# Ordering of the shared stream, staging and output buffers between the attention phase, the FFN quantiser and the final layernorm

A Trainium2 kernel in raw Bass for eight cores, reviewed for correctness before it was run.

## The reference

~~~python
import numpy as np
import jax
import jax.numpy as jnp
def _softmax(x, axis=-1):
    return jax.nn.softmax(x, axis=axis)
def _gelu(x):
    return jax.nn.gelu(x, approximate=True)
def _silu(x):
    return jax.nn.silu(x)
def _sigmoid(x):
    return jax.nn.sigmoid(x)
def _layernorm(x, axis=-1, eps=1e-5):
    m = jnp.mean(x, axis=axis, keepdims=True)
    v = jnp.var(x, axis=axis, keepdims=True)
    return (x - m) / jnp.sqrt(v + eps)
def _scatter_add(tgt, idx, src, axis=0):
    return tgt.at[idx].add(src)
def _segment_sum(src, seg, n):
    return jax.ops.segment_sum(src, seg, n)
kernel_name = 'mk_seq_postln_d1_jaxref_2048_dc5923'
def setup_inputs(seed: int = 0):
    np.random.seed(seed)
    _w = jnp.asarray
    def _L0_attn_setup():
        import jax, jax.numpy as jnp
        import numpy as np
        B, S, H, NH, D = (2, 4096, 2048, 16, 128)
        CHUNK = 64
        def _deltanet_scan(q, k, u):
            b, h, s, d = q.shape
            n = s // CHUNK
            def to_chunks(x):
                return x.reshape(b, h, n, CHUNK, d).transpose(2, 0, 1, 3, 4)
            qc, kc, uc = (to_chunks(q), to_chunks(k), to_chunks(u))
            mask = jnp.tril(jnp.ones((CHUNK, CHUNK), dtype=bool))
            def step(state, inp):
                qq, kk, uu = inp
                att = jnp.einsum('bhid,bhjd->bhij', qq, kk)
                att = jnp.where(mask, att, 0.0)
                o = jnp.einsum('bhij,bhjd->bhid', att, uu) + jnp.einsum('bhde,bhie->bhid', state, qq)
                new_state = state + jnp.einsum('bhid,bhie->bhde', uu, kk)
                return (new_state, o)
            state0 = jnp.zeros((b, h, d, d), q.dtype)
            final_state, outs = jax.lax.scan(step, state0, (qc, kc, uc))
            out = outs.transpose(1, 2, 0, 3, 4).reshape(b, h, s, d)
            return (out, final_state)
        def _reference_tuple_inner(hidden_states, Wq, Wk, Wv, Wb, Wo):
            b, s, _ = hidden_states.shape
            def heads(x):
                return x.reshape(b, s, NH, D).transpose(0, 2, 1, 3)
            q = heads(hidden_states @ Wq)
            k = heads(hidden_states @ Wk)
            v = heads(hidden_states @ Wv)
            beta = jax.nn.sigmoid(heads(hidden_states @ Wb))
            attn, final_state = _deltanet_scan(q, k, beta * v)
            attn = attn.transpose(0, 2, 1, 3).reshape(b, s, NH * D)
            return (attn @ Wo, final_state)
        key = jax.random.key(seed)
        ks = jax.random.split(key, 6)
        sc = 1.0 / np.sqrt(H).astype(np.float32)
        return {'hidden_states': jax.random.normal(ks[0], (B, S, H), jnp.float32), 'Wq': jax.random.normal(ks[1], (H, NH * D), jnp.float32) * sc, 'Wk': jax.random.normal(ks[2], (H, NH * D), jnp.float32) * sc, 'Wv': jax.random.normal(ks[3], (H, NH * D), jnp.float32) * sc, 'Wb': jax.random.normal(ks[4], (H, NH * D), jnp.float32) * sc, 'Wo': jax.random.normal(ks[5], (NH * D, H), jnp.float32) * sc}
    _L0_attn_in = _L0_attn_setup()
    def _L0_ffn_setup():
        import jax, jax.numpy as jnp
        import numpy as np
        EPS = 1e-08
        def rms_norm(x, eps=EPS):
            mean = jnp.mean(x, axis=-1, keepdims=True)
            var = jnp.var(x, axis=-1, keepdims=True)
            return (x - mean) / jnp.sqrt(var + eps)
        def activation_quant(x):
            s = 127.0 / jnp.max(jnp.abs(x), axis=-1, keepdims=True)
            return jnp.clip(jnp.round(s * x), -128, 127) / s
        def ternary_matmul(x, w):
            return jnp.matmul(x, jnp.sign(w).T)
        key = jax.random.key(seed)
        k0, k1, k2, k3 = jax.random.split(key, 4)
        B, S, D, H = (4, 2048, 2048, 8192)
        x = jax.random.normal(k0, (B, S, D), dtype=jnp.float32)
        W_g = jax.random.normal(k1, (H, D), dtype=jnp.float32) * 0.01
        W_u = jax.random.normal(k2, (H, D), dtype=jnp.float32) * 0.01
        W_d = jax.random.normal(k3, (D, H), dtype=jnp.float32) * 0.01
        return {'x': x, 'W_g': W_g, 'W_u': W_u, 'W_d': W_d}
    _L0_ffn_in = _L0_ffn_setup()
    _d = {
        "L0_attn_hidden_states": _L0_attn_in["hidden_states"],
        "L0_attn_Wq": _L0_attn_in["Wq"],
        "L0_attn_Wk": _L0_attn_in["Wk"],
        "L0_attn_Wv": _L0_attn_in["Wv"],
        "L0_attn_Wb": _L0_attn_in["Wb"],
        "L0_attn_Wo": _L0_attn_in["Wo"],
        "L0_ffn_W_g": _L0_ffn_in["W_g"],
        "L0_ffn_W_u": _L0_ffn_in["W_u"],
        "L0_ffn_W_d": _L0_ffn_in["W_d"],
    }
    _x0 = _d["L0_attn_hidden_states"]
    _d["L0_attn_hidden_states"] = jax.random.normal(jax.random.fold_in(jax.random.key(seed), 1), (8, 2048, 2048), dtype=_x0.dtype)
    del _x0
    return _d
def reference(L0_attn_hidden_states, L0_attn_Wq, L0_attn_Wk, L0_attn_Wv, L0_attn_Wb, L0_attn_Wo, L0_ffn_W_g, L0_ffn_W_u, L0_ffn_W_d):
    def _L0_attn_ref(hidden_states, Wq, Wk, Wv, Wb, Wo):
        import jax, jax.numpy as jnp
        import numpy as np
        B, S, H, NH, D = (2, 4096, 2048, 16, 128)
        CHUNK = 64
        def _deltanet_scan(q, k, u):
            b, h, s, d = q.shape
            n = s // CHUNK
            def to_chunks(x):
                return x.reshape(b, h, n, CHUNK, d).transpose(2, 0, 1, 3, 4)
            qc, kc, uc = (to_chunks(q), to_chunks(k), to_chunks(u))
            mask = jnp.tril(jnp.ones((CHUNK, CHUNK), dtype=bool))
            def step(state, inp):
                qq, kk, uu = inp
                att = jnp.einsum('bhid,bhjd->bhij', qq, kk)
                att = jnp.where(mask, att, 0.0)
                o = jnp.einsum('bhij,bhjd->bhid', att, uu) + jnp.einsum('bhde,bhie->bhid', state, qq)
                new_state = state + jnp.einsum('bhid,bhie->bhde', uu, kk)
                return (new_state, o)
            state0 = jnp.zeros((b, h, d, d), q.dtype)
            final_state, outs = jax.lax.scan(step, state0, (qc, kc, uc))
            out = outs.transpose(1, 2, 0, 3, 4).reshape(b, h, s, d)
            return (out, final_state)
        def _reference_tuple_inner(hidden_states, Wq, Wk, Wv, Wb, Wo):
            b, s, _ = hidden_states.shape
            def heads(x):
                return x.reshape(b, s, NH, D).transpose(0, 2, 1, 3)
            q = heads(hidden_states @ Wq)
            k = heads(hidden_states @ Wk)
            v = heads(hidden_states @ Wv)
            beta = jax.nn.sigmoid(heads(hidden_states @ Wb))
            attn, final_state = _deltanet_scan(q, k, beta * v)
            attn = attn.transpose(0, 2, 1, 3).reshape(b, s, NH * D)
            return (attn @ Wo, final_state)
        return _reference_tuple_inner(hidden_states, Wq, Wk, Wv, Wb, Wo)[0]
    def _L0_ffn_ref(x, W_g, W_u, W_d):
        import jax, jax.numpy as jnp
        import numpy as np
        EPS = 1e-08
        def rms_norm(x, eps=EPS):
            mean = jnp.mean(x, axis=-1, keepdims=True)
            var = jnp.var(x, axis=-1, keepdims=True)
            return (x - mean) / jnp.sqrt(var + eps)
        def activation_quant(x):
            s = 127.0 / jnp.max(jnp.abs(x), axis=-1, keepdims=True)
            return jnp.clip(jnp.round(s * x), -128, 127) / s
        def ternary_matmul(x, w):
            return jnp.matmul(x, jnp.sign(w).T)
        xq = activation_quant(rms_norm(x))
        g = jax.nn.silu(ternary_matmul(xq, W_g))
        u = ternary_matmul(xq, W_u)
        p = g * u
        return ternary_matmul(p, W_d)
    x = L0_attn_hidden_states
    x = _layernorm(x + _L0_attn_ref(x, L0_attn_Wq, L0_attn_Wk, L0_attn_Wv, L0_attn_Wb, L0_attn_Wo), axis=-1)
    x = _layernorm(x + _L0_ffn_ref(x, L0_ffn_W_g, L0_ffn_W_u, L0_ffn_W_d), axis=-1)
    return x
~~~

## The kernel before

This version failed with a data race:

~~~text
RaceCondition: Single-core race (core 0)
WRITE(ph3b) without proper synchronization with prior op WRITE(ph3b) that updates stream_in3 to 16, but this WRITE only waited on stream_in3 >= 0. The prior op is SDMA packets on SWDGE queue 0 (qPoolDynamic) engines 0,1,2,3,4,5,6,7,8,9,10,11,12,13,14,15 (#272 on engine 0).
Prior Instruction I-33937 :  PL DMACopy out=[dt.bfloat16@ph3b_set+6144:[[8192, 128], [1, 2048]]] in=[dt.bfloat16@sstream_set+786432:[[2048, 128], [1, 2048]]] queue=qPoolDynamic mode=Copy oob_is_err=True cce_op=AluOpType.bypass single_packet=False ant_dge_precooked=False  update:S[stream_in3]+=16
Current Instruction I-3618 : ACT Activation out=[dt.bfloat16@ph3b_set+6144:[[8192, 128], [1, 2048]]] in=[dt.float32@tmpf_set:[[2048, 128], [1, 2048]], dt.float32@stats_set+64:[[96, 128], [1, 1]], dt.float32@stats_set+62:[[96, 128], [1, 1]], 0] func=ActivationFunctionType.Identity  update:S[ln1_applied]++1
~~~

~~~python
import contextlib
import numpy as np
import concourse.bass as bass
import concourse.mybir as mybir
from concourse.bass_utils import run_bass_kernel_spmd
F32 = mybir.dt.float32
BF16 = mybir.dt.bfloat16
AF = mybir.ActivationFunctionType
ALU = mybir.AluOpType
AX = mybir.AxisListType
S = 2048
D = 2048
NH = 16
FH = 8192
CH = 64
TA = 512
TF = 512
NTA = S // TA
NTF = S // TF
NTB = TA // 128
NDC = D // 128
NFC = FH // 128
CPT = TA // CH
NCHUNK = S // CH
LN_EPS = 1e-5
RMS_EPS = 1e-8
WNAMES = ("wq", "wk", "wb", "wv", "wo")
PUMPS = (10, 10, 10, 10, 8, 8)
NSTRIP = 192
SS = 4096
AT = (6144, 6656)
ST0 = 6144
def build():
    nc = bass.Bass("TRN2", target_bir_lowering=False)
    x_h = nc.dram_tensor("x", [S, D], F32, kind="ExternalInput").ap()
    w_h = {nm: nc.dram_tensor(nm, [D, D], F32, kind="ExternalInput").ap()
           for nm in WNAMES}
    wgt_h = nc.dram_tensor("wgt", [D, FH], F32, kind="ExternalInput").ap()
    wut_h = nc.dram_tensor("wut", [D, FH], F32, kind="ExternalInput").ap()
    wdt_h = nc.dram_tensor("wdt", [FH, D], F32, kind="ExternalInput").ap()
    xt_h = nc.dram_tensor("xt", [D, S], F32, kind="ExternalInput").ap()
    mask_h = nc.dram_tensor("maskb", [128, 512], F32, kind="ExternalInput").ap()
    y_h = nc.dram_tensor("y", [S, D], F32, kind="ExternalOutput").ap()
    swx = {nm: nc.dram_tensor("s" + nm, [D, D], BF16, kind="Internal").ap()
           for nm in WNAMES}
    swgT = nc.dram_tensor("swgT", [D, FH], BF16, kind="Internal").ap()
    swuT = nc.dram_tensor("swuT", [D, FH], BF16, kind="Internal").ap()
    swdT = nc.dram_tensor("swdT", [FH, D], BF16, kind="Internal").ap()
    sq = nc.dram_tensor("sq", [TA, D], BF16, kind="Internal").ap()
    sk = nc.dram_tensor("sk", [TA, D], BF16, kind="Internal").ap()
    sstream = nc.dram_tensor("sstream", [S, D], BF16, kind="Internal").ap()
    sxq = nc.dram_tensor("sxq", [S, D], BF16, kind="Internal").ap()
    stack = contextlib.ExitStack()
    with stack:
        def sb(name, shape, dt, **kw):
            return stack.enter_context(nc.sbuf_tensor(name, shape, dt, **kw))
        def sem(name):
            return stack.enter_context(nc.semaphore(name))
        ph1 = [sb(f"ph1_{i}", [128, 8192], BF16, is_transpose_dest=True)
               for i in range(4)]
        ph2 = [sb(f"ph2_{i}", [128, 16384], BF16) for i in range(2)]
        ph3a = sb("ph3a", [128, 8192], BF16, is_transpose_dest=True)
        ph3b = sb("ph3b", [128, 8192], BF16)
        state_sb = sb("state_sb", [128, NH * 128], BF16)
        lnin = sb("lnin", [128, D], F32)
        outst = sb("outst", [128, D], F32)
        tmpf = sb("tmpf", [128, D], F32)
        maskb = sb("mask_sb", [128, 512], F32)
        stats = sb("stats", [128, 96], F32)
        wdb = [sb(f"wdb_{i}", [128, 512], BF16, is_transpose_dest=True)
               for i in range(4)]
        pb = [stack.enter_context(nc.psum_tensor(f"pb{i}", [128, 512], F32))
              for i in range(8)]
        x_fm, q_fm, k_fm, k_tok = ph1
        u_tok = ph3a
        xq_fm = ph3a
        stgb = ph3b[:, ST0:ST0 + 2048]
        eps_ln = stats[:, 88:89]
        eps_rms = stats[:, 89:90]
        s_mask = sem("mask_in")
        s_cast = {nm: sem("cast_" + nm) for nm in WNAMES}
        s_xfm = sem("xfm_in")
        s_strip_in = [sem(f"strip_in{i}") for i in range(2)]
        s_strip_out = [sem(f"strip_out{i}") for i in range(2)]
        s_half = [sem(f"half_in{i}") for i in range(2)]
        s_qspill = [sem(f"q_spill{i}") for i in range(4)]
        s_kspill = sem("k_spill")
        s_qtr = sem("q_transposed")
        s_ktr = sem("k_transposed")
        s_xld = [sem(f"x_in{i}") for i in range(2)]
        s_stg = sem("stream_out")
        s_qld = sem("quant_in")
        s_qwr = sem("quant_out")
        s_xqtr = sem("xq_transposed")
        s_strm = [sem(f"stream_in{i}") for i in range(4)]
        s_span_s = [sem(f"span_sync{i}") for i in range(2)]
        s_span_a = [sem(f"span_act{i}") for i in range(2)]
        s_wd = [sem(f"wd_in{i}") for i in range(4)]
        s_y = [sem(f"y_out{i}") for i in range(2)]
        t_proj = sem("proj_mm")
        t_att = sem("att_mm")
        t_o = sem("o_mm")
        t_state = sem("state_mm")
        t_wo = sem("wo_mm")
        t_gu = sem("gu_mm")
        t_wd = sem("wd_mm")
        v_eps = sem("eps_set")
        v_q = sem("q_evac")
        v_k = sem("k_evac")
        v_u = sem("u_evac")
        v_mask = sem("att_masked")
        v_o = sem("o_evac")
        v_state = sem("state_evac")
        v_wo = sem("wo_added")
        v_var1 = sem("ln1_var")
        v_nmi1 = sem("ln1_nmi")
        v_varq = sem("quant_var")
        v_nmiq = sem("quant_nmi")
        v_qs = sem("quant_scaled")
        v_xq = sem("quant_done")
        v_p = sem("p_done")
        v_wd = sem("wd_added")
        v_var2 = sem("ln2_var")
        v_nmi2 = sem("ln2_nmi")
        a_sign = sem("strip_signed")
        a_beta = sem("beta_done")
        a_sd1 = sem("ln1_sd")
        a_ap1 = sem("ln1_applied")
        a_sdq = sem("quant_sd")
        a_rm = sem("quant_normed")
        a_abs = sem("quant_abs")
        a_silu = sem("silu_done")
        a_sd2 = sem("ln2_sd")
        a_ap2 = sem("ln2_applied")
        strips = []
        for w_hh, s_hh, nrow in ((wgt_h, swgT, D), (wut_h, swuT, D),
                                 (wdt_h, swdT, FH)):
            for r in range(nrow // 128):
                for c in range((FH if nrow == D else D) // 2048):
                    rows = slice(r * 128, (r + 1) * 128)
                    cols = slice(c * 2048, (c + 1) * 2048)
                    strips.append((w_hh[rows, cols], s_hh[rows, cols]))
        def strip_range(t, j):
            a = t * sum(PUMPS) + sum(PUMPS[:j])
            return range(min(a, NSTRIP), min(a + PUMPS[j], NSTRIP))
        GROUPS = [(half, fgl, tb) for half in range(2) for fgl in range(2)
                  for tb in range(NTB)]
        def n_group(t, half, fgl, tb):
            return t * 16 + half * 8 + fgl * 4 + tb + 1
        def n_proj(t, widx, half, fgl, tb):
            return t * 64 + widx * 16 + half * 8 + fgl * 4 + tb + 1
        def n_half(t, widx):
            return t * 5 + widx + 1
        def span_use(f, is_u, sidx):
            return f * 8 + is_u * 4 + sidx // 2 + 1
        def p_sl(fc):
            return ph2[fc // 32][:, (fc % 32) * 512:(fc % 32 + 1) * 512]
        def stream_sl(tb):
            return ph3b[:, tb * 2048:(tb + 1) * 2048]
        def span_piece(par, dc):
            dst = ph1[par * 2 + dc // 8]
            return dst[:, (dc % 8) * 1024:(dc % 8 + 1) * 1024]
        def span_src(w_s, sidx, dc):
            return w_s[dc * 128:(dc + 1) * 128, sidx * 1024:(sidx + 1) * 1024]
        def gpsimd_program(e):
            for nm in WNAMES:
                e.dma_start(swx[nm][:, :], w_h[nm][:, :]).then_inc(s_cast[nm], 16)
            def load_xfm(t):
                for dc in range(NDC):
                    e.dma_start(
                        x_fm[:, dc * 512:(dc + 1) * 512],
                        xt_h[dc * 128:(dc + 1) * 128, t * TA:(t + 1) * TA],
                    ).then_inc(s_xfm, 16)
            def strip_loads(t, j):
                for i in strip_range(t, j):
                    if i >= 2:
                        e.wait_ge(s_strip_out[i % 2], 16 * (i // 2))
                    e.dma_start(ph3b[:, (i % 2) * 2048:(i % 2 + 1) * 2048],
                                strips[i][0]).then_inc(s_strip_in[i % 2], 16)
            def quant_io(f, tb):
                n = f * 4 + tb
                row = f * TF + tb * 128
                e.wait_ge(s_stg, 64 * (f + 1))
                if n:
                    e.wait_ge(s_qwr, 16 * n)
                if f >= 2 and tb == 0:
                    e.wait_ge(s_y[0], 32 * (f - 1))
                e.dma_start(outst[:, :], sstream[row:row + 128, :]).then_inc(s_qld, 16)
                e.wait_ge(v_xq, n + 1)
                e.dma_start(sxq[row:row + 128, :], outst[:, :]).then_inc(s_qwr, 16)
            load_xfm(0)
            for t in range(NTA):
                if t >= 2:
                    quant_io(0, (t - 2) * 2)
                    quant_io(0, (t - 2) * 2 + 1)
                for j in range(4):
                    strip_loads(t, j)
                if t + 1 < NTA:
                    e.wait_ge(t_proj, 64 * (t + 1))
                    load_xfm(t + 1)
                strip_loads(t, 4)
                strip_loads(t, 5)
            for f in range(NTF):
                for tb in range(NTB):
                    e.wait_ge(s_stg, 64 * (f + 1))
                    if f == 0:
                        for i in range(2):
                            e.wait_ge(s_strip_out[i], 16 * (NSTRIP // 2))
                        for j in range(4):
                            e.wait_ge(s_qspill[j], 64 * NTA)
                        e.wait_ge(t_wo, 16 * NTA)
                    else:
                        e.wait_ge(v_wd, 16 * f)
                        e.wait_ge(a_ap2, 4 * f)
                    row = f * TF + tb * 128
                    e.dma_start(stream_sl(tb), sstream[row:row + 128, :]).then_inc(s_strm[tb], 16)
                if f + 1 < NTF:
                    for tb in range(NTB):
                        quant_io(f + 1, tb)
        def sync_program(e):
            e.dma_start(maskb[:, :], mask_h[:, :]).then_inc(s_mask, 16)
            for t in range(NTA):
                for j in range(4):
                    e.wait_ge(s_qspill[j], 64 * (t + 1))
                if t:
                    e.wait_ge(t_wo, 16 * t)
                for h in range(NH):
                    e.dma_start(q_fm[:, h * 512:(h + 1) * 512],
                                sq[:, h * 128:(h + 1) * 128],
                                transpose=True).then_inc(s_qtr, 16)
                e.wait_ge(s_kspill, 256 * (t + 1))
                if t:
                    e.wait_ge(t_state, 32 * t)
                for h in range(NH):
                    e.dma_start(k_fm[:, h * 512:(h + 1) * 512],
                                sk[:, h * 128:(h + 1) * 128],
                                transpose=True).then_inc(s_ktr, 16)
            def load_xq(f):
                e.wait_ge(s_qwr, 64 * (f + 1))
                if f == 0:
                    e.wait_ge(t_wo, 16 * NTA)
                e.wait_ge(v_xq, 4 * (f + 1))
                for dc in range(NDC):
                    e.dma_start(xq_fm[:, dc * 512:(dc + 1) * 512],
                                sxq[f * TF:(f + 1) * TF, dc * 128:(dc + 1) * 128],
                                transpose=True).then_inc(s_xqtr, 16)
            def load_span(f, is_u, sidx):
                par = sidx % 2
                use = span_use(f, is_u, sidx)
                if use > 1:
                    e.wait_ge(t_gu, f * 128 + is_u * 64 + (sidx - 1) * 8)
                else:
                    e.wait_ge(s_stg, 64 * NTA)
                    for i in range(2):
                        e.wait_ge(s_strip_out[i], 16 * (NSTRIP // 2))
                if sidx < 2 and is_u:
                    e.wait_ge(a_silu, 64 * (f + 1))
                if sidx < 2 and not is_u and f:
                    e.wait_ge(t_gu, 128 * f)
                for dc in range(0, NDC, 2):
                    e.dma_start(span_piece(par, dc),
                                span_src(swuT if is_u else swgT, sidx, dc),
                                ).then_inc(s_span_s[par], 16)
            load_xq(0)
            for f in range(NTF):
                for is_u in range(2):
                    for sidx in range(8):
                        if f and not is_u and sidx < 2:
                            continue
                        load_span(f, is_u, sidx)
                for dg in range(4):
                    for fc in range(0, NFC, 2):
                        m = (f * 4 + dg) * 64 + fc
                        if m >= 4:
                            e.wait_ge(t_wd, m - 3)
                        e.dma_start(wdb[fc % 4][:, :],
                                    swdT[fc * 128:(fc + 1) * 128, dg * 512:(dg + 1) * 512],
                                    ).then_inc(s_wd[fc % 4], 16)
                if f + 1 < NTF:
                    load_xq(f + 1)
                    load_span(f + 1, 0, 0)
                    load_span(f + 1, 0, 1)
            for i in range(2):
                e.wait_ge(s_y[i], 32 * NTF)
        def scalar_program(e):
            def load_half(t, widx, half):
                if t >= NTA:
                    return
                if widx >= 1:
                    e.wait_ge(t_proj, n_proj(t, widx - 1, half, 1, NTB - 1))
                elif t:
                    e.wait_ge(t_wo, 16 * t)
                e.wait_ge(s_cast[WNAMES[widx]], 16)
                for g in range(4):
                    o3 = ph2[half][:, g * 4096:(g + 1) * 4096].rearrange(
                        "p (a c) -> p a c", a=4)
                    i3 = swx[WNAMES[widx]][g * 512:(g + 1) * 512,
                                           half * 1024:(half + 1) * 1024]
                    i3t = i3.rearrange("(a q) c -> a q c", a=4).transpose([1, 0, 2])
                    e.dma_start(o3, i3t).then_inc(s_half[half], 16)
            def strip_signs(t, j):
                for i in strip_range(t, j):
                    buf = ph3b[:, (i % 2) * 2048:(i % 2 + 1) * 2048]
                    e.wait_ge(s_strip_in[i % 2], 16 * (i // 2 + 1))
                    e.sign(buf, buf).then_inc(a_sign, 1)
                    e.wait_ge(a_sign, i + 1)
                    e.dma_start(strips[i][1], buf).then_inc(s_strip_out[i % 2], 16)
            def quant(f, tb):
                n = f * 4 + tb
                e.wait_ge(v_eps, 1)
                e.wait_ge(v_varq, n + 1)
                e.activation(stats[:, 29:30], stats[:, 25:26], AF.Sqrt,
                             bias=eps_rms).then_inc(a_sdq, 1)
                e.wait_ge(v_nmiq, n + 1)
                e.activation(lnin[:, :], outst[:, :], AF.Identity,
                             bias=stats[:, 28:29],
                             scale=stats[:, 26:27]).then_inc(a_rm, 1)
                e.wait_ge(v_qs, n + 1)
                e.sign(lnin[:, :], outst[:, :])
                e.activation(tmpf[:, :], outst[:, :], AF.Abs).then_inc(a_abs, 1)
            def load_span(f, is_u, sidx):
                par = sidx % 2
                use = span_use(f, is_u, sidx)
                if use > 1:
                    e.wait_ge(t_gu, f * 128 + is_u * 64 + (sidx - 1) * 8)
                else:
                    e.wait_ge(s_stg, 64 * NTA)
                    e.wait_ge(s_kspill, 256 * NTA)
                    for i in range(2):
                        e.wait_ge(s_strip_out[i], 16 * (NSTRIP // 2))
                if sidx < 2 and is_u:
                    e.wait_ge(a_silu, 64 * (f + 1))
                if sidx < 2 and not is_u and f:
                    e.wait_ge(t_gu, 128 * f)
                for dc in range(1, NDC, 2):
                    e.dma_start(span_piece(par, dc),
                                span_src(swuT if is_u else swgT, sidx, dc),
                                ).then_inc(s_span_a[par], 16)
            load_half(0, 0, 0)
            load_half(0, 0, 1)
            for t in range(NTA):
                for half, fgl, tb in GROUPS:
                    fg = half * 2 + fgl
                    e.wait_ge(v_q, n_group(t, half, fgl, tb))
                    if t:
                        e.wait_ge(s_qtr, 256 * t)
                    e.dma_start(sq[tb * 128:(tb + 1) * 128, fg * 512:(fg + 1) * 512],
                                ph3b[:, SS + fg * 512:SS + (fg + 1) * 512],
                                ).then_inc(s_qspill[fg], 16)
                    if fgl == 1 and tb == NTB - 1:
                        load_half(t, 1, half)
                if t >= 2:
                    quant(0, (t - 2) * 2)
                    quant(0, (t - 2) * 2 + 1)
                strip_signs(t, 0)
                for half, fgl, tb in GROUPS:
                    fg = half * 2 + fgl
                    e.wait_ge(v_k, n_group(t, half, fgl, tb))
                    if t:
                        e.wait_ge(s_ktr, 256 * t)
                    e.dma_start(sk[tb * 128:(tb + 1) * 128, fg * 512:(fg + 1) * 512],
                                k_tok[:, tb * 2048 + fg * 512:tb * 2048 + (fg + 1) * 512],
                                ).then_inc(s_kspill, 16)
                    if fgl == 1 and tb == NTB - 1:
                        load_half(t, 2, half)
                strip_signs(t, 1)
                for half, fgl, tb in GROUPS:
                    fg = half * 2 + fgl
                    e.wait_ge(t_proj, n_proj(t, 2, half, fgl, tb))
                    if t:
                        e.wait_ge(t_state, 32 * t)
                    e.activation(
                        u_tok[:, tb * 2048 + fg * 512:tb * 2048 + (fg + 1) * 512],
                        pb[4 + (tb % 2) * 2 + fgl][:, :], AF.Sigmoid).then_inc(a_beta, 1)
                    if fgl == 1 and tb == NTB - 1:
                        load_half(t, 3, half)
                strip_signs(t, 2)
                load_half(t, 4, 0)
                load_half(t, 4, 1)
                strip_signs(t, 3)
                strip_signs(t, 4)
                for tb in range(NTB):
                    def load_x(tb):
                        n = t * 4 + tb
                        if n >= 2:
                            e.wait_ge(a_ap1, n - 1)
                        if t >= 2 and tb < 2:
                            e.wait_ge(v_xq, 2 * (t - 1))
                        buf = lnin if tb % 2 == 0 else tmpf
                        row = t * TA + tb * 128
                        e.dma_start(buf[:, :], x_h[row:row + 128, :]).then_inc(s_xld[tb % 2], 16)
                    if tb == 0:
                        load_x(0)
                        load_x(1)
                    elif tb >= 2:
                        load_x(tb)
                    n = t * 4 + tb
                    b = 36 * (tb % 2)
                    buf = lnin if tb % 2 == 0 else tmpf
                    row = t * TA + tb * 128
                    e.wait_ge(v_eps, 1)
                    e.wait_ge(v_var1, n + 1)
                    e.activation(stats[:, b + 29:b + 30], stats[:, b + 25:b + 26],
                                 AF.Sqrt, bias=eps_ln).then_inc(a_sd1, 1)
                    e.wait_ge(v_nmi1, n + 1)
                    if n:
                        e.wait_ge(s_stg, 16 * n)
                    e.activation(stgb, buf[:, :], AF.Identity,
                                 bias=stats[:, b + 28:b + 29],
                                 scale=stats[:, b + 26:b + 27]).then_inc(a_ap1, 1)
                    e.wait_ge(a_ap1, n + 1)
                    e.dma_start(sstream[row:row + 128, :], stgb).then_inc(s_stg, 16)
                load_half(t + 1, 0, 0)
                load_half(t + 1, 0, 1)
                strip_signs(t, 5)
            for f in range(NTF):
                for is_u in range(2):
                    for sidx in range(8):
                        if not (f and not is_u and sidx < 2):
                            load_span(f, is_u, sidx)
                        if is_u:
                            continue
                        for jfc in range(8):
                            fc = sidx * 8 + jfc
                            e.wait_ge(t_gu, f * 128 + fc + 1)
                            e.activation(p_sl(fc), pb[jfc % 3][:, :],
                                         AF.Silu).then_inc(a_silu, 1)
                for dg in range(4):
                    if f + 1 < NTF:
                        quant(f + 1, dg)
                    for fc in range(1, NFC, 2):
                        m = (f * 4 + dg) * 64 + fc
                        if m >= 4:
                            e.wait_ge(t_wd, m - 3)
                        e.dma_start(wdb[fc % 4][:, :],
                                    swdT[fc * 128:(fc + 1) * 128, dg * 512:(dg + 1) * 512],
                                    ).then_inc(s_wd[fc % 4], 16)
                if f + 1 < NTF:
                    load_span(f + 1, 0, 0)
                    load_span(f + 1, 0, 1)
                for tb in range(NTB):
                    n = f * 4 + tb
                    b = 36 * (tb % 2)
                    buf = outst if tb % 2 == 0 else tmpf
                    row = f * TF + tb * 128
                    e.wait_ge(v_var2, n + 1)
                    e.activation(stats[:, b + 29:b + 30], stats[:, b + 25:b + 26],
                                 AF.Sqrt, bias=eps_ln).then_inc(a_sd2, 1)
                    e.wait_ge(v_nmi2, n + 1)
                    e.activation(buf[:, :], stream_sl(tb), AF.Identity,
                                 bias=stats[:, b + 28:b + 29],
                                 scale=stats[:, b + 26:b + 27]).then_inc(a_ap2, 1)
                    e.wait_ge(a_ap2, n + 1)
                    e.dma_start(y_h[row:row + 128, :], buf[:, :]).then_inc(s_y[tb % 2], 16)
        def tensor_program(e):
            def proj(t, widx):
                for half, fgl, tb in GROUPS:
                    bi = 4 + (tb % 2) * 2 + fgl
                    e.wait_ge(s_half[half], 64 * n_half(t, widx))
                    if widx == 0 and half == 0 and tb < 2:
                        if t:
                            e.wait_ge(v_wo, (t - 1) * 16 + (2 + tb) * 4 + 2 + fgl + 1)
                    else:
                        if tb >= 2:
                            w0, n0 = widx, n_group(t, half, fgl, tb - 2)
                        elif half:
                            w0, n0 = widx, n_group(t, 0, fgl, tb + 2)
                        else:
                            w0, n0 = widx - 1, n_group(t, 1, fgl, tb + 2)
                        e.wait_ge((v_q, v_k, a_beta, v_u)[w0], n0)
                    for dc in range(NDC):
                        mm = e.matmul(
                            pb[bi][:, :],
                            x_fm[:, dc * 512 + tb * 128:dc * 512 + (tb + 1) * 128],
                            ph2[half][:, dc * 1024 + fgl * 512:dc * 1024 + (fgl + 1) * 512],
                            start=(dc == 0), stop=(dc == NDC - 1), skip_group_check=True)
                    mm.then_inc(t_proj, 1)
            def scan(t):
                for c in range(CPT):
                    g = t * CPT + c
                    boff = (c % 2) * 64
                    tb = c // 2
                    for hb in range(2):
                        if c == 0:
                            e.wait_ge(v_u, n_group(t, 1, hb, 2))
                            e.wait_ge(s_ktr, 256 * (t + 1))
                            e.wait_ge(s_qtr, 256 * (t + 1))
                        if g:
                            e.wait_ge(v_mask, (g - 1) * 2 + hb + 1)
                        for hh in range(8):
                            h = hb * 8 + hh
                            cs = slice(h * 512 + c * 64, h * 512 + (c + 1) * 64)
                            mm = e.matmul(pb[4 + hb][boff:boff + 64, hh * 64:(hh + 1) * 64],
                                          k_fm[:, cs], q_fm[:, cs],
                                          start=True, stop=True, skip_group_check=True)
                        mm.then_inc(t_att, 1)
                    for hb in range(2):
                        e.wait_ge(v_mask, g * 2 + hb + 1)
                        if g:
                            e.wait_ge(v_o, (g - 1) * 2 + hb + 1)
                        if c == 0:
                            e.wait_ge(v_u, 16 * (t + 1))
                        for hh in range(8):
                            h = hb * 8 + hh
                            sbk = h // 4
                            u_l = u_tok[boff:boff + 64,
                                        tb * 2048 + h * 128:tb * 2048 + (h + 1) * 128]
                            at_r = ph3b[boff:boff + 64,
                                        AT[hb] + hh * 64:AT[hb] + (hh + 1) * 64]
                            o_ap = pb[6 + hb][:, hh * 64:(hh + 1) * 64]
                            if g and h % 4 == 0:
                                e.wait_ge(v_state, (g - 1) * 4 + sbk + 1)
                            mm = e.matmul(o_ap, u_l, at_r, start=True, stop=(g == 0),
                                          skip_group_check=True)
                            if g:
                                mm = e.matmul(
                                    o_ap, state_sb[:, h * 128:(h + 1) * 128],
                                    q_fm[:, h * 512 + c * 64:h * 512 + (c + 1) * 64],
                                    start=False, stop=True, skip_group_check=True)
                            if hh == 7:
                                mm.then_inc(t_o, 1)
                            kt_l = k_tok[boff:boff + 64,
                                         tb * 2048 + h * 128:tb * 2048 + (h + 1) * 128]
                            mm = e.matmul(pb[sbk][:, (h % 4) * 128:(h % 4 + 1) * 128],
                                          kt_l, u_l, start=(g == 0 and h % 4 == 0),
                                          stop=(g == NCHUNK - 1 and h % 4 == 3),
                                          skip_group_check=True)
                            if h % 4 == 3:
                                mm.then_inc(t_state, 1)
            def out_proj(t):
                for tb in range(NTB):
                    for dg in range(4):
                        half, dgl = dg // 2, dg % 2
                        bi = 4 + (tb % 2) * 2 + dgl
                        e.wait_ge(s_half[half], 64 * n_half(t, 4))
                        if tb == 0 and dg == 0:
                            e.wait_ge(v_o, 16 * (t + 1))
                        if dg >= 2:
                            e.wait_ge(v_wo, t * 16 + tb * 4 + dg - 1)
                        elif tb >= 2:
                            e.wait_ge(v_wo, t * 16 + (tb - 2) * 4 + dg + 3)
                        for fc in range(NDC):
                            mm = e.matmul(
                                pb[bi][:, :],
                                q_fm[:, fc * 512 + tb * 128:fc * 512 + (tb + 1) * 128],
                                ph2[half][:, fc * 1024 + dgl * 512:fc * 1024 + (dgl + 1) * 512],
                                start=(fc == 0), stop=(fc == NDC - 1), skip_group_check=True)
                        mm.then_inc(t_wo, 1)
            for t in range(NTA):
                e.wait_ge(s_xfm, 256 * (t + 1))
                for widx in range(4):
                    proj(t, widx)
                scan(t)
                out_proj(t)
            for f in range(NTF):
                for is_u in range(2):
                    for sidx in range(8):
                        par = sidx % 2
                        use = span_use(f, is_u, sidx)
                        for jfc in range(8):
                            bi = jfc % 3
                            e.wait_ge(s_span_s[par], 128 * use)
                            e.wait_ge(s_span_a[par], 128 * use)
                            if jfc >= 3:
                                n = sidx * 8 + jfc - 3 + 1
                            else:
                                n = sidx * 8 - 8 + (6, 7, 5)[bi] + 1
                            if n > 0:
                                e.wait_ge(v_p if is_u else a_silu, f * 64 + n)
                            elif is_u:
                                e.wait_ge(a_silu, (f + 1) * 64 + n)
                            elif f:
                                e.wait_ge(v_p, f * 64 + n)
                            e.wait_ge(s_xqtr, 256 * (f + 1))
                            for dc in range(NDC):
                                mm = e.matmul(
                                    pb[bi][:, :],
                                    span_piece(par, dc)[:, jfc * 128:(jfc + 1) * 128],
                                    xq_fm[:, dc * 512:(dc + 1) * 512],
                                    start=(dc == 0), stop=(dc == NDC - 1),
                                    skip_group_check=True)
                            mm.then_inc(t_gu, 1)
                for dg in range(4):
                    for fc in range(NFC):
                        m = (f * 4 + dg) * 64 + fc
                        e.wait_ge(s_wd[fc % 4], 16 * (m // 4 + 1))
                        if fc == 0:
                            e.wait_ge(v_p, 64 * (f + 1))
                        for tb in range(NTB):
                            if fc == 0 and (f or dg):
                                e.wait_ge(v_wd, (f * 4 + dg - 1) * 4 + tb + 1)
                            elif fc == 0:
                                e.wait_ge(v_wo, 16 * NTA)
                            mm = e.matmul(pb[4 + tb][:, :],
                                          p_sl(fc)[:, tb * 128:(tb + 1) * 128],
                                          wdb[fc % 4][:, :],
                                          start=(fc == 0), stop=(fc == NFC - 1),
                                          skip_group_check=True)
                        mm.then_inc(t_wd, 1)
        def vector_program(e):
            def ln_stats(src, b, var_sem, sd_sem, nmi_sem, n):
                e.drain()
                for i in range(4):
                    e.bn_stats(stats[:, b + i * 6:b + (i + 1) * 6],
                               src[:, i * 512:(i + 1) * 512])
                e.drain()
                e.bn_aggr(stats[:, b + 24:b + 26],
                          stats[:, b:b + 24]).then_inc(var_sem, 1)
                e.wait_ge(sd_sem, n + 1)
                e.reciprocal(stats[:, b + 26:b + 27], stats[:, b + 29:b + 30])
                e.drain()
                e.tensor_tensor(stats[:, b + 27:b + 28], stats[:, b + 24:b + 25],
                                stats[:, b + 26:b + 27], op=ALU.mult)
                e.drain()
                e.tensor_scalar_mul(stats[:, b + 28:b + 29],
                                    stats[:, b + 27:b + 28], -1.0).then_inc(nmi_sem, 1)
            def quant(f, tb, in_wdb):
                n = f * 4 + tb
                e.wait_ge(s_qld, 16 * (n + 1))
                if in_wdb:
                    e.wait_ge(a_ap1, 8 if tb < 2 else 12)
                else:
                    e.wait_ge(t_gu, 128 * f)
                    if tb == 0 and f >= 2:
                        e.wait_ge(s_y[1], 32 * (f - 1))
                ln_stats(outst, 0, v_varq, a_sdq, v_nmiq, n)
                e.wait_ge(a_rm, n + 1)
                e.tensor_reduce(stats[:, 80:81], lnin[:, :], axis=AX.X, op=ALU.max,
                                apply_absolute_value=True)
                e.drain()
                e.reciprocal(stats[:, 81:82], stats[:, 80:81])
                e.drain()
                e.tensor_scalar_mul(stats[:, 82:83], stats[:, 81:82], 127.0)
                e.tensor_scalar_mul(stats[:, 83:84], stats[:, 80:81], 1.0 / 127.0)
                e.drain()
                e.tensor_scalar_mul(outst[:, :], lnin[:, :],
                                    stats[:, 82:83]).then_inc(v_qs, 1)
                e.wait_ge(a_abs, n + 1)
                e.tensor_scalar_add(tmpf[:, :], tmpf[:, :], 0.5)
                e.drain()
                e.tensor_copy(outst[:, :], tmpf[:, :])
                e.drain()
                for kb in (64.0, 32.0, 16.0, 8.0, 4.0, 2.0, 1.0):
                    if in_wdb:
                        for j in range(4):
                            e.tensor_scalar(wdb[j][:, :], tmpf[:, j * 512:(j + 1) * 512],
                                            kb, kb, op0=ALU.is_ge, op1=ALU.mult)
                        e.drain()
                        for j in range(4):
                            e.tensor_tensor(tmpf[:, j * 512:(j + 1) * 512],
                                            tmpf[:, j * 512:(j + 1) * 512],
                                            wdb[j][:, :], op=ALU.subtract)
                    else:
                        e.tensor_scalar(ph3a[:, 0:2048], tmpf[:, :], kb, kb,
                                        op0=ALU.is_ge, op1=ALU.mult)
                        e.drain()
                        e.tensor_tensor(tmpf[:, :], tmpf[:, :], ph3a[:, 0:2048],
                                        op=ALU.subtract)
                    e.drain()
                e.tensor_tensor(tmpf[:, :], outst[:, :], tmpf[:, :], op=ALU.subtract)
                e.drain()
                e.tensor_scalar_min(tmpf[:, :], tmpf[:, :], 127.0)
                e.drain()
                e.scalar_tensor_tensor(outst[:, :], lnin[:, :], stats[:, 83:84],
                                       tmpf[:, :], op0=ALU.mult,
                                       op1=ALU.mult).then_inc(v_xq, 1)
            e.memset(stats[:, 88:89], LN_EPS)
            e.memset(stats[:, 89:90], RMS_EPS).then_inc(v_eps, 1)
            for t in range(NTA):
                for half, fgl, tb in GROUPS:
                    fg = half * 2 + fgl
                    e.wait_ge(t_proj, n_proj(t, 0, half, fgl, tb))
                    if t or tb:
                        e.wait_ge(s_qspill[fg], 16 * (t * 4 + tb))
                    e.tensor_copy(ph3b[:, SS + fg * 512:SS + (fg + 1) * 512],
                                  pb[4 + (tb % 2) * 2 + fgl][:, :]).then_inc(v_q, 1)
                if t >= 2:
                    quant(0, (t - 2) * 2, True)
                    quant(0, (t - 2) * 2 + 1, True)
                for half, fgl, tb in GROUPS:
                    fg = half * 2 + fgl
                    e.wait_ge(t_proj, n_proj(t, 1, half, fgl, tb))
                    if t:
                        e.wait_ge(t_state, 32 * t)
                        e.wait_ge(s_kspill, 256 * t)
                    e.tensor_copy(k_tok[:, tb * 2048 + fg * 512:tb * 2048 + (fg + 1) * 512],
                                  pb[4 + (tb % 2) * 2 + fgl][:, :]).then_inc(v_k, 1)
                for half, fgl, tb in GROUPS:
                    fg = half * 2 + fgl
                    sl = u_tok[:, tb * 2048 + fg * 512:tb * 2048 + (fg + 1) * 512]
                    e.wait_ge(t_proj, n_proj(t, 3, half, fgl, tb))
                    e.wait_ge(a_beta, n_group(t, half, fgl, tb))
                    e.tensor_tensor(sl, sl, pb[4 + (tb % 2) * 2 + fgl][:, :],
                                    op=ALU.mult).then_inc(v_u, 1)
                for c in range(CPT):
                    g = t * CPT + c
                    boff = (c % 2) * 64
                    for hb in range(2):
                        e.wait_ge(t_att, g * 2 + hb + 1)
                        if g:
                            e.wait_ge(t_state, 4 * g)
                        if c == 0:
                            e.wait_ge(s_mask, 16)
                            if t:
                                e.wait_ge(s_stg, 64 * t)
                        e.tensor_tensor(ph3b[boff:boff + 64, AT[hb]:AT[hb] + 512],
                                        pb[4 + hb][boff:boff + 64, :],
                                        maskb[boff:boff + 64, :],
                                        op=ALU.mult).then_inc(v_mask, 1)
                    oq = q_fm[:, :].rearrange("p (h s) -> p h s", h=NH)
                    for hb in range(2):
                        e.wait_ge(t_o, g * 2 + hb + 1)
                        e.tensor_copy(oq[:, hb * 8:(hb + 1) * 8, c * 64:(c + 1) * 64],
                                      pb[6 + hb][:, :].rearrange("p (h s) -> p h s", h=8),
                                      ).then_inc(v_o, 1)
                    if g < NCHUNK - 1:
                        for sbk in range(4):
                            e.wait_ge(t_state, g * 4 + sbk + 1)
                            e.tensor_copy(state_sb[:, sbk * 512:(sbk + 1) * 512],
                                          pb[sbk][:, :]).then_inc(v_state, 1)
                for tb in range(NTB):
                    n = t * 4 + tb
                    buf = lnin if tb % 2 == 0 else tmpf
                    for dg in range(4):
                        e.wait_ge(t_wo, t * 16 + tb * 4 + dg + 1)
                        e.wait_ge(s_xld[tb % 2], 16 * (2 * t + tb // 2 + 1))
                        e.tensor_tensor(buf[:, dg * 512:(dg + 1) * 512],
                                        buf[:, dg * 512:(dg + 1) * 512],
                                        pb[4 + (tb % 2) * 2 + dg % 2][:, :],
                                        op=ALU.add).then_inc(v_wo, 1)
                    ln_stats(buf, 36 * (tb % 2), v_var1, a_sd1, v_nmi1, n)
            for f in range(NTF):
                for fc in range(NFC):
                    e.wait_ge(t_gu, f * 128 + 64 + fc + 1)
                    e.wait_ge(a_silu, f * 64 + fc + 1)
                    e.tensor_tensor(p_sl(fc), p_sl(fc), pb[(fc % 8) % 3][:, :],
                                    op=ALU.mult).then_inc(v_p, 1)
                for dg in range(4):
                    if f + 1 < NTF:
                        quant(f + 1, dg, False)
                    for tb in range(NTB):
                        e.wait_ge(t_wd, (f * 4 + dg + 1) * 64)
                        e.wait_ge(s_strm[tb], 16 * (f + 1))
                        o = stream_sl(tb)[:, dg * 512:(dg + 1) * 512]
                        e.tensor_tensor(o, o, pb[4 + tb][:, :],
                                        op=ALU.add).then_inc(v_wd, 1)
                for tb in range(NTB):
                    n = f * 4 + tb
                    if f + 1 < NTF and tb == 0:
                        e.wait_ge(s_qwr, 64 * (f + 2))
                    ln_stats(stream_sl(tb), 36 * (tb % 2), v_var2, a_sd2, v_nmi2, n)
        with nc.Block() as block:
            @block.sync
            def _(e):
                sync_program(e)
            @block.scalar
            def _(e):
                scalar_program(e)
            @block.tensor
            def _(e):
                tensor_program(e)
            @block.vector
            def _(e):
                vector_program(e)
            @block.gpsimd
            def _(e):
                gpsimd_program(e)
    return nc
_MASK = None
def _mask_const():
    global _MASK
    if _MASK is None:
        tri = np.triu(np.ones((64, 64), dtype=np.float32))
        _MASK = np.ascontiguousarray(np.tile(tri, (2, 8)))
    return _MASK
def kernel(L0_attn_hidden_states, L0_attn_Wq, L0_attn_Wk, L0_attn_Wv,
           L0_attn_Wb, L0_attn_Wo, L0_ffn_W_g, L0_ffn_W_u, L0_ffn_W_d):
    x = np.ascontiguousarray(np.asarray(L0_attn_hidden_states,
                                        dtype=np.float32))
    ws = {
        "wq": np.ascontiguousarray(np.asarray(L0_attn_Wq, dtype=np.float32)),
        "wk": np.ascontiguousarray(np.asarray(L0_attn_Wk, dtype=np.float32)),
        "wv": np.ascontiguousarray(np.asarray(L0_attn_Wv, dtype=np.float32)),
        "wb": np.ascontiguousarray(np.asarray(L0_attn_Wb, dtype=np.float32)),
        "wo": np.ascontiguousarray(np.asarray(L0_attn_Wo, dtype=np.float32)),
        "wgt": np.ascontiguousarray(np.asarray(L0_ffn_W_g, dtype=np.float32).T),
        "wut": np.ascontiguousarray(np.asarray(L0_ffn_W_u, dtype=np.float32).T),
        "wdt": np.ascontiguousarray(np.asarray(L0_ffn_W_d, dtype=np.float32).T),
        "maskb": _mask_const(),
    }
    nc = build()
    in_maps = []
    for b in range(8):
        m = {"x": np.ascontiguousarray(x[b]),
             "xt": np.ascontiguousarray(x[b].T)}
        m.update(ws)
        in_maps.append(m)
    res = run_bass_kernel_spmd(nc, in_maps, core_ids=list(range(8)))
    return np.stack([r["y"] for r in res.results], axis=0)
~~~

## The change

The first FFN stream loads now wait until every first-layernorm tile has been stored, because those loads overwrite the staging area that the layernorm writes through. The second layernorm's apply on the Scalar engine now waits for whatever last used `outst` or `tmpf`: the earlier y store in the same block, the next block's quantiser, or, in the last block, the previous block's y stores. The wait on the Vector engine that only partly covered this is removed.

~~~diff
--- before.py
+++ after.py
@@ -201,9 +201,9 @@
                 strip_loads(t, 4)
                 strip_loads(t, 5)
             for f in range(NTF):
                 for tb in range(NTB):
-                    e.wait_ge(s_stg, 64 * (f + 1))
+                    e.wait_ge(s_stg, 64 * (f + 1 if f else NTA))
                     if f == 0:
                         for i in range(2):
                             e.wait_ge(s_strip_out[i], 16 * (NSTRIP // 2))
                         for j in range(4):
@@ -446,8 +446,15 @@
                     e.wait_ge(v_var2, n + 1)
                     e.activation(stats[:, b + 29:b + 30], stats[:, b + 25:b + 26],
                                  AF.Sqrt, bias=eps_ln).then_inc(a_sd2, 1)
                     e.wait_ge(v_nmi2, n + 1)
+                    if tb >= 2:
+                        e.wait_ge(s_y[tb % 2], 16 * (2 * f + 1))
+                    elif f + 1 < NTF:
+                        e.wait_ge(s_qwr, 64 * (f + 2))
+                        e.wait_ge(v_xq, 4 * (f + 2))
+                    else:
+                        e.wait_ge(s_y[tb % 2], 32 * f)
                     e.activation(buf[:, :], stream_sl(tb), AF.Identity,
                                  bias=stats[:, b + 28:b + 29],
                                  scale=stats[:, b + 26:b + 27]).then_inc(a_ap2, 1)
                     e.wait_ge(a_ap2, n + 1)
@@ -745,10 +752,8 @@
                         e.tensor_tensor(o, o, pb[4 + tb][:, :],
                                         op=ALU.add).then_inc(v_wd, 1)
                 for tb in range(NTB):
                     n = f * 4 + tb
-                    if f + 1 < NTF and tb == 0:
-                        e.wait_ge(s_qwr, 64 * (f + 2))
                     ln_stats(stream_sl(tb), 36 * (tb % 2), v_var2, a_sd2, v_nmi2, n)
         with nc.Block() as block:
             @block.sync
             def _(e):
~~~

## The check

The check is the build for the chip, then a run in the instruction-level simulator with its race detector on. The run must end, and the outputs must be finite and agree with the reference within bounds. The ways it can end:

A. it passes
B. a data race: two accesses to the same memory (SBUF, PSUM or DRAM) that nothing orders, a PSUM bank conflict among them
C. a semaphore race: a wait that different increments can meet, or an increment or clear that is not ordered with a wait and can change what the wait sees
D. deadlock or hang: instructions wait on each other for ever, whether the build finds the cycle, the simulator stops, or the run times out
E. NaN or inf turns up in an output or on the way
F. wrong values: finite, but they differ from the reference by more than the check allows
G. a read of memory that was never written or still holds another tile's data, or an access out of bounds
H. the build refuses the kernel: no space, an operand or instruction that the hardware rules do not allow, or a check of the builder such as low-precision accumulation
I. the chip stops the program with an error

## The review, before the run

The earlier trace stopped at the first-layernorm apply into `stgb` that met the f=0 load of `stream_sl(3)`. That DMA needed `t_wo` at 64, so the attention phase had already run under the detector almost to its end. The open ground is the FFN phase and the numbers.

**`ph3b`, reported race.** `stgb` is columns 6144:8192, the same bytes as `stream_sl(3)`. `s_stg` gains 16 per tile over 16 tiles, so `64 * (f + 1 if f else NTA)` is 256 at f=0, which is every stage-out DMA. The other old users are covered: strips (16*96 on each semaphore), q spill (256 each), and the `AT` reads by `t_wo`. For f≥1, `v_wd` 16f and `a_ap2` 4f cover the adds and the applies. `bn_stats` is covered through `v_var2` and `v_nmi2`.

**`outst` and `tmpf` in the second layernorm.** These deserve the least trust.
- tb 2 and 3 wait for `16 * (2 * f + 1)`. Two stores per block per semaphore make this exactly the tb 0 or tb 1 store.
- For f<3, tb 0 and 1 wait on `s_qwr` 64(f+2) and `v_xq` 4(f+2), which is all four quantiser tiles of f+1, computed and stored.
- Stores of block f-1 are reached indirectly. `quant_io(f+1,0)` waits `s_y[0]` 32f, and the Vector `quant(f+1,0)` waits `s_y[1]` 32f before the Abs write to `tmpf`.
- For f=3 there is no later quantiser, and `32 * f` = 96 is six stores.
- No later y store can meet an earlier wait, since it is issued behind these waits.

**Removed Vector wait.** `ln_stats` reads `stream_sl` and writes `stats` only, so it needs no `s_qwr`. Columns 26 and 28 are rewritten only after `sd_sem`, which the Scalar engine raises after its earlier applies.

**Hang.** `quant_io(f+1)` follows the block-f stream loads, which need the second layernorm of f-1. That in turn needs `s_qwr` 64(f+1), produced in the preceding GpSimd trip. Scalar runs `quant(f+1,dg)` and then the odd `wdb` loads, in the order in which Vector and Tensor consume them. No cycle found.

**Spans in `ph1`.** Global span G reuses the slot of G-2, and the wait equals 8(G-1) `t_gu`. Each load adds 8*16 = 128 per issuing engine, matching `128 * use`. First use waits for `s_stg` 256, with the k spill waited on both queues.

**`wdb`.** The `t_wd` wait at m-3 frees m-4. The `s_wd` target 16*(m//4+1) is right. Scratch use by `quant(0)` ends before `v_xq` 4, which `load_xq(0)` waits for.

**`ph3a`.** Scratch use waits for `t_gu` 128(f+1). The reload waits for `v_xq` and `s_qwr`.

**PSUM.** Gate and up rotate over banks 0–2. Counts (6,7,5) name the last user of each bank, and the cases `a_silu` and `v_p` check at n≤0. The first use follows state evacuations that Tensor waited for at g=31. Banks 4–7 wait on `v_wo` 64, then `v_wd`. State accumulation starts each bank once and relies on cleared written-bits for the other three heads. This agrees with the Trainium skill's page "PSUM — Partial Sum Buffer": a start clears the bits of the whole bank, and a later write onto clear bits overwrites.

**`p_sl`.** The silu for f+1 waits on a `t_gu` that comes after all down-projection matmuls in Tensor order.

**Vector read-after-write.** Every dependent step in `quant` and `ln_stats` has `e.drain()` or a semaphore between.

**Layouts.** The attention mask (j≤i), the state as [e,d], the weight slices and the transposed FFN weights match the reference.

**Numerics.** bf16 attention gives about 0.5 % error. With a quantiser step near 0.027, rounding flips raise xq error to roughly 1 %, and the product to 1.5–2 % rms of the output. Rounding is half up, harmless. No overflow or division by zero is seen. The bound is not known, so this is the main remaining risk.

A 0.79, B 0.06, C 0.02, D 0.03, E 0.01, F 0.07, G 0.01, H 0.01, I 0.00

Forecast: A

## The result

The version passed the check. It also gave the right result on a Trainium2 chip.

## Why

The pass and the chip run say that the version as a whole held in those runs. The earlier run settles one place directly: with the f=0 stream load waiting for `s_stg` at 64, the load of `stream_sl(3)` and a layernorm apply into `stgb` raced. For the other places the reasons come from the code.

**Stream load against the staging area.** `stgb` is `ph3b[:, ST0:ST0 + 2048]` with `ST0 = 6144`, the same columns as `stream_sl(3)`. Each of the 16 first-layernorm tiles adds 16 to `s_stg`, so the count ends at 256. `e.wait_ge(s_stg, 64 * (f + 1 if f else NTA))` asks for 256 at f=0. Each staging store is issued after `e.wait_ge(a_ap1, n + 1)`, so all applies into `stgb` are done by then. For f≥1 the wait is already met, and `v_wd` at 16f with `a_ap2` at 4f guard the reuse.

The longer wait does not hang. It stands after GpSimd's whole t loop, and nothing the last `s_stg` increments need comes after it on GpSimd. Putting 256 into `quant_io` as well would have been a small slip with a large effect. Its call at t=2 stands before `load_xfm(3)`, and the last tiles need that load (not run).

**`outst` and `tmpf` within one block.** The apply of tile 2 rewrites `outst`, which the y store of tile 0 reads; tiles 3 and 1 share `tmpf` in the same way. Each `s_y` semaphore gains 32 per block, so `16 * (2 * f + 1)` is reached exactly when the first store of block f on that semaphore is complete. A wait of `32 * f` there would leave that store's source free to be overwritten while the store is in flight. The earlier version had no wait there, and its run stopped before this place, so the race without it is not run.

**`outst` and `tmpf` across blocks.** For f<3, `s_qwr` at 64(f+2) means all four `sxq` stores of block f+1 have read `outst`. `v_xq` at 4(f+2) means the Vector engine has finished with `tmpf`. The y stores of block f-1 are covered earlier: `quant_io(f+1, 0)` waits for `s_y[0]` at 32f, and the Vector `quant(f+1, 0)` waits for `s_y[1]` at 32f. At f=3 there is no next quantiser, so `e.wait_ge(s_y[tb % 2], 32 * f)` asks for 96, the six stores of blocks 0 to 2.

**No cycle.** On Scalar, `quant(f+1, dg)` for all four dg precedes the second layernorm of block f. On Vector the order is the same. GpSimd issues `quant_io(f+1, tb)` in trip f, before the stream loads of trip f+1 that need `a_ap2`. So the counts for `s_qwr` and `v_xq` can be reached while Scalar waits.

**The removed Vector wait.** It delayed `ln_stats`, which reads `stream_sl` and writes `stats`. It protected the buffers only indirectly, through `v_var2` and `v_nmi2`. The waits now stand directly before the write.

**State in PSUM.** `start=(g == 0 and h % 4 == 0)` starts each bank once. A start for every head at g=0 would clear the bits of its neighbours, whose next matmul would then overwrite the first chunk (not run).

The evidence does not show the error margin, nor which of the new waits in the second layernorm the detector would have demanded.

## On a chip

The version also gave the right result on a Trainium2 chip, but that shows the values of that execution, not every timing of DMAs against engines. The Trainium skill's page "DMA: Bandwidth & Descriptors" says that a DMA's data has all landed only once the full increment of 16 has arrived, so safety for other timings rests on the semaphore counts in the code.

## The review in hindsight

The forecast was right. The deciding step was "tb 2 and 3 wait for `16 * (2 * f + 1)`. Two stores per block per semaphore make this exactly the tb 0 or tb 1 store", together with tracing block f-1's stores through `s_y[0]` and `s_y[1]` at 32f. Working out 256 for the stream load showed that the race reported earlier is closed.

There is a gap. The paragraph on hangs follows the FFN loop: the quantiser of block f+1, the stream loads and the `wdb` loads. It does not ask whether `s_stg` can reach 256 while GpSimd stands at the new, longer f=0 wait. The order of the GpSimd program answers it: all strip loads, `load_xfm` calls and `quant_io(0, ...)` calls come before that line.

The numerics were left as the main risk with no bound known. The check accepted them, but the margin is not shown.

## What to carry to other kernels

When two names cover the same columns, count every use of the old name before letting the new name write: here a wait for a quarter of the staging stores raced, and a wait for all 16 passed. When a wait is lengthened, check in code order that nothing the last increment needs comes after the waiter on its own engine. For a staging buffer shared by several tiles of a block, work out the count for the store inside the same block, for the previous block, and for the last block, where a usual guard may be missing.
